# A change to a kernel

A Trainium2 kernel in raw Bass. Each change is traced through the code before it is run; then its result is given, and at the end why.

## The inputs

From the reference program:

~~~python
kernel_name = 'mk_early_fusion_d1_tok_img2048_r4_0b6e7c'
~~~

The reference program's inputs, by name, type and shape:

~~~text
x: float32 [8, 256, 64, 2]
txt: float32 [8, 128, 512]
L0_tok_log_dt: float32 [256]
L0_tok_B_ri: float32 [256, 64, 2]
L0_tok_inv_A_real: float32 [256, 64]
L0_tok_A_imag: float32 [256, 64]
L0_attn_Wq: float32 [512, 512]
L0_attn_Wk: float32 [128, 512]
L0_attn_Wv: float32 [128, 512]
L0_attn_Wo: float32 [512, 512]
L0_ffn_gate_w: float32 [64, 512]
L0_ffn_w_gate: float32 [64, 512, 352]
L0_ffn_w_up: float32 [64, 512, 352]
L0_ffn_w_down: float32 [64, 352, 512]
L0_ffn_sw_gate: float32 [512, 704]
L0_ffn_sw_up: float32 [512, 704]
L0_ffn_sw_down: float32 [704, 512]
~~~

## The kernel

This version passes the check below. Parts that the changes do not touch are left out, as marked.

~~~python
from contextlib import ExitStack
import numpy as np
import concourse.bass as bass
from concourse import mybir
F32 = mybir.dt.float32
F32R = mybir.dt.float32r
BF16 = mybir.dt.bfloat16
U32 = mybir.dt.uint32
ALU = mybir.AluOpType
ACT = mybir.ActivationFunctionType
AX = mybir.AxisListType
P = 128
# ... lines 13 to 15 left out
EARLY = 2
SHARED_UNITS = 15
class Arena:
    def __init__(self, nc, name, tensor, base):
        self.nc, self.name, self.tensor, self.base, self.views = nc, name, tensor, base, 0
    def view(self, offset, dims, dtype):
        assert offset + int(np.prod(dims)) <= self.tensor.shape[1]
        self.views += 1
        return self.nc.alloc_sbuf_tensor_at(f"{self.name}_view{self.views}", [P] + list(dims), dtype,
                                            offset=self.base + 4 * offset)[:]
def part(arena, offset, dims, dtype=F32):
    return arena.view(offset, dims, dtype)
class Shared:
    def __init__(self, arena, D, IS, SEQ):
        self.KC, self.NT, self.SEQ, self.D, self.IS = D // P, SEQ // P, SEQ, D, IS
# ... lines 31 to 49 left out
    def into_hidden(self, T, out, c, g):
        last = 3 * self.KC - 1
        for n in range(last + 1):
            k, (xa, wa) = n // 3, ((0, 0), (0, 1), (1, 0))[n % 3]
            m = T.matmul(out, self.gu[:, wa, g, k, self.SO[c]:self.SO[c] + self.SW[c]], self.x2[:, xa, k, :],
                         start=(n == 0), stop=(n == last))
        return m
    def out_of_hidden(self, T, out, s):
        last = 3 * self.SC - 1
        for n in range(last + 1):
            c, (xa, wa) = n // 3, ((0, 0), (0, 1), (1, 0))[n % 3]
            m = T.matmul(out, self.h[0:self.SW[c], xa, c, s * P:(s + 1) * P], self.d[0:self.SW[c], wa, c, :],
                         start=(n == 0), stop=(n == last))
        return m
class Late:
    def __init__(self, arena, KC, D, E, SEQ, CAP, I):
# ... lines 66 to 74 left out
        self.scatter = part(arena, n + E // 2, [E], U32)[0:CAP]
        self.after = n
# ... lines 77 to 81 left out
def load_gate_up(sp, place, w_gate, w_up, p, done):
    for e in range(2):
        for g, w in enumerate((w_gate, w_up)):
            sp.dma_start(place[:, e, g], w[2 * p + e].rearrange("(p k) i -> p k i", p=P)).then_inc(done, 16)
def load_down(sp, place, w_down, p, done):
    I = w_down.shape[1]
    full = I // P
    for e in range(2):
        sp.dma_start(place[:, e, 0:full, :], w_down[2 * p + e][0:full * P, :].rearrange("(c p) d -> p c d", p=P))\
            .then_inc(done, 16)
        sp.dma_start(place[0:I - full * P, e, full, :], w_down[2 * p + e][full * P:I, :]).then_inc(done, 16)
def state_space_phase(nc, x, log_dt, B_ri, inv_A_real, A_imag, ident_in, h_dram, bulk, arena, late,
# ... lines 94 to 101 left out
    with ExitStack() as ctx:
        def sb(name, shape, dt=F32):
            return ctx.enter_context(nc.sbuf_tensor(name, shape, dt))
        def ps(name, shape, dt=F32):
            return ctx.enter_context(nc.psum_tensor(name, shape, dt))
        def sem(name):
            return ctx.enter_context(nc.semaphore(name))
# ... lines 109 to 127 left out
        E = part(late.arena, 4096 + 2 * HALF * NA, [2, CH, HALF])
# ... lines 129 to 137 left out
        D = Wq.shape[1]
        KC = D // P
# ... lines 140 to 254 left out
        def _(dve):
            chain = [0]
            def link(ins):
                chain[0] += 1
                ins.then_inc(dve_step, 1)
                dve.wait_ge(dve_step, chain[0])
# ... lines 261 to 269 left out
            V.tensor_scalar(dr[:], xr[:], -1.0, 1.0, ALU.mult, ALU.add)
# ... lines 271 to 273 left out
            link(V.tensor_tensor(inv[:], inv[:], t2[:], ALU.add))
            link(V.reciprocal(inv[:], inv[:]))
            link(V.tensor_tensor(t1[:], t1[:], t2[:], ALU.add))
            link(V.tensor_scalar(t1[:], t1[:], -1.0, 1.0, ALU.mult, ALU.add))
# ... lines 278 to 287 left out
            link(V.tensor_tensor(t3[:], t3[:], xr[:], ALU.add))
# ... lines 289 to 303 left out
            def squared(re, im, a, b):
                V.tensor_tensor(wt[:, 0], a, b, ALU.add)
# ... lines 306 to 315 left out
            while n < NA:
# ... lines 317 to 327 left out
                link(V.tensor_tensor(o[1], o[1], t[1], ALU.add))
# ... lines 329 to 341 left out
            def sums(o, t):
                V.tensor_tensor(o[0], o[0], t[0], ALU.subtract)
                return V.tensor_tensor(o[1], o[1], t[1], ALU.add)
# ... lines 345 to 389 left out
        def _(pe):
            T = nc.tensor
            pe.wait_ge(x_in, 16 * 3)
            for r in range(2):
                for c in range(CH):
                    m = T.transpose(psT[:, 1 + 2 * r + c // 4, c % 4, :], C[:, c, :, :, r].rearrange("p s n -> p (s n)"),
# ... lines 396 to 398 left out
            for j in range(4):
                m = T.transpose(psT[:, 0, j, :], zg[:, j].rearrange("p s n -> p (s n)"), ident)
# ... lines 401 to 403 left out
            def weights_left(n):
                pe.wait_ge(w_hi_done, n + 1)
                wait(pe, w_lo_done, n)
                for k in range(KC):
                    ks = slice(k * P, (k + 1) * P)
                    T.matmul(psK[:, 2, ks], rows[:, n, ks], ident, start=True, stop=False)
                    m = T.matmul(psK[:, 2, ks], minus_one, halves(n)[0][:, k, :], start=False, stop=True)
                m.then_inc(w_left, 1)
            for n in range(NW + 1):
                wait(pe, w_hi_done, n - 1)
                for k in range(KC):
                    ks = slice(k * P, (k + 1) * P)
                    if n < NW:
                        m = T.transpose(psK[:, n % 2, ks], rows[:, n, ks], ident)
                    else:
                        m = T.transpose(psK[:, n % 2, k * NE:(k + 1) * NE], grow[:, ks], ident[0:NE, 0:NE])
# ... lines 420 to 424 left out
            for k in range(NCHUNK):
# ... lines 426 to 430 left out
                for i in range(HPB):
                    for t in range(4):
                        for s in range(2):
                            half = slice(64 * s, 64 * s + 64)
                            for g in range(2):
                                h = g * HPB + i
                                m = T.matmul(result_bank(k, s)[g * CA:(g + 1) * CA, i * STEP:(i + 1) * STEP],
# ... lines 438 to 440 left out
def shape_constants(B, SEQ, E, CAP):
    HD = 32
    NT = SEQ // P
# ... lines 444 to 449 left out
    return {
# ... lines 451 to 453 left out
        "upper": np.stack([(t[:, None] < t[None]).astype(np.float32), np.ones((P, P), np.float32)], axis=1),
# ... lines 455 to 459 left out
def wait(engine, semaphore, value):
    if type(value) is int and value <= 0:
        return
    engine.wait_ge(semaphore, value)
# ... lines 464 to 468 left out
def attention_phase(nc, h_dram, txt, tabs, WxT, WoT, gwT, acc, xrow, x2T_dram, slot_table, consts, bulk,
                    arena, experts, shared, staged, added, late, rows_in, staged1):
    (cos_in, sin_in, ident_in, upper_in, tok_in, slot_in) = tabs
    B, NA, S0, STEP = h_dram.shape
    D = NA * STEP
    SEQ = S0 + txt.shape[1]
    NT = SEQ // P
    KC = D // P
# ... lines 477 to 479 left out
    E, TOPK, CAP = 64, 6, 64
# ... lines 481 to 485 left out
    with ExitStack() as ctx:
        def sb(name, shape, dt=F32):
            return ctx.enter_context(nc.sbuf_tensor(name, shape, dt))
        def sem(name):
            return ctx.enter_context(nc.semaphore("at_" + name))
        ident = late.ident
        ones = sb("at_ones", [P, HD])
        upper = sb("at_upper", [P, 2, P], BF16)
# ... lines 494 to 526 left out
        def x2_of(d):
            return x2_last if d == B - 1 else x2_rows
# ... lines 529 to 541 left out
        base = sb("at_base", [P, E])
# ... lines 543 to 552 left out
        ps = ctx.enter_context(nc.psum_tensor("at_ps", [P, 8, 512], F32))
# ... lines 554 to 561 left out
        raw_scores, max_ready = sem("raw_scores"), sem("max_ready")
# ... lines 563 to 567 left out
        var2_ready, rstd2_ready, x2_ready = sem("var2_ready"), sem("rstd2_ready"), sem("x2_ready")
        x2_turned, x2T_ready, logits_ready, lg_copied = sem("x2_turned"), sem("x2T_ready"), sem("logits_ready"), sem("lg_copied")
        gmax_ready, gexp_ready, mask_ready = sem("gmax_ready"), sem("gexp_ready"), sem("mask_ready")
        pos_ready, pos_read, place_ready = sem("pos_ready"), sem("pos_read"), sem("place_ready")
        slot_rows_ready, score_rows, slots_ready = sem("slot_rows_ready"), sem("score_rows"), sem("slots_ready")
        h2_stored, x2_stored, x2T_stored, scattered = sem("h2_stored"), sem("x2_stored"), sem("x2T_stored"), [sem(f"scattered{i}") for i in range(2)]
        stats_step, row_step, route_step = sem("stats_step"), sem("row_step"), sem("route_step")
# ... lines 575 to 580 stand in the diff
        s_silu_done, s_mult_done = sem("s_silu_done"), sem("s_mult_done")
        s_hi_done, s_lo_done, so_ready = sem("s_hi_done"), sem("s_lo_done"), sem("so_ready")
        block = ctx.enter_context(nc.Block())
        SC, SW = shared.SC, shared.SW
        w_gate, w_up, w_down, sw_gate, sw_up, sw_down = experts
        pair_gu, pair_d = pair_places(bulk, KC, w_gate.shape[2], (w_gate.shape[2] + P - 1) // P, D)
        def piece(n):
            if n < 2 * KC:
                g, k = n // KC, n % KC
                return shared.gu_raw[:, 1, g, k, :], shared.gu[:, 0, g, k, :], shared.gu[:, 1, g, k, :]
            c = n - 2 * KC
            return shared.d_raw[0:SW[c], 1, c, :], shared.d[0:SW[c], 0, c, :], shared.d[0:SW[c], 1, c, :]
        PIECES = 2 * KC + SC
        PIECE_SLOT = {5 + n: (n,) for n in range(8)}
        def gate_bank(i, c):
# ... lines 596 to 601 stand in the diff
        HALF_UNITS = UNITS // 2
        RAW_FROM = NH // 2
        PER_SLOT = UNITS // (NH - RAW_FROM)
        Q_SLOT = {1: 0, 2: 1, 4: 2}
        KV_SLOT = {2: 0, 3: 1, 5: 2}
        OUT_FIRST = {9: 0, 10: 2, 12: 5, 13: 7, 14: 8, 15: 10}
        OUT_SECOND = {9: 1, 10: 3, 11: 4, 12: 6, 14: 9, 15: 11}
# ... lines 609 to 614 stand in the diff
        STACK = 16 * (2 * 6 + P // HD)
        def unit(u):
            half, v = u // HALF_UNITS, u % HALF_UNITS
            return half, v // 2 % NT, v // (2 * NT), 2 * half + v % 2
        def raw_units(b, n):
            if b == 0 and n < REP:
                return 0, range(HALF_UNITS + PER_SLOT * n, HALF_UNITS + PER_SLOT * (n + 1))
# ... lines 622 to 632 left out
        def _(sp):
            def rows_in(dst, b, done):
                for s in range(S0 // P):
                    sp.dma_start(dst[:, s, :].rearrange("p (a d) -> p a d", a=NA),
                                 h_dram[b, :, s * P:(s + 1) * P, :].rearrange("a p d -> p a d")).then_inc(done, 16)
                sp.dma_start(dst[:, S0 // P:NT, :], txt[b].rearrange("(s p) d -> p s d", p=P)).then_inc(done, 16)
# ... lines 639 to 653 left out
            def load_shared_weights():
                for done, count in ((q_ready, NT), (kv_ready, NT), (heads_turned, NTILE), (qb_ready, NTILE),
                                    (stacked[0], STACK), (stacked[1], STACK)):
                    sp.wait_ge(done, count * B)
                for g, w in enumerate((sw_gate, sw_up)):
                    sp.dma_start(shared.gu_raw[:, 1, g], w.rearrange("(k p) i -> p k i", p=P)).then_inc(w_staged[g], 16)
                sp.wait_ge(x2T_stored, 16 * (B - 3))
                shared_rows_in(0)
            def shared_rows_in(i):
                wait(sp, s_up_done, SC * i)
                sp.dma_start(shared.x2_raw[:, 1], x2T_dram[i]).then_inc(x2_in, 16)
            def store_turned(d):
# ... lines 666 to 674 stand in the diff
                    .then_inc(h2_stored, 16)
            rows_in(xn, 0, a_in)
            sp.dma_start(ident, ident_in).then_inc(ident_ok, 16)
            for dst, src in ((cos, cos_in), (sin, sin_in), (upf, upper_in),
                             (tokf[:], tok_in), (iota[:], slot_in[0]), (slot0[:], slot_in[1])):
                sp.dma_start(dst, src).then_inc(consts_in, 16)
            sp.wait_ge(ones_ok, 1)
            sp.dma_start(xrow[B * SEQ:B * SEQ + CAP, :], x2_rows[0:CAP, 0, :]).then_inc(pads_in, 16)
            sp.dma_start(acc[B * SEQ:B * SEQ + CAP, :], x2_rows[0:CAP, 0, 0:D]).then_inc(pads_in, 16)
            for b in ITERATIONS:
                nxt, main, prev, prev2, prev3 = flags(b)
# ... lines 686 to 692 left out
                if nxt and a + 1 < B:
                    sp.wait_ge(x_turned, KC * (a + 1))
                    rows_in(xn, a + 1, a_in)
                if b == 0:
                    sp.wait_ge(mrow_ready, 2)
                    stack_max(1)
                if prev:
                    wait(sp, h2_stored, 16 * c)
                    wait(sp, x2_ready, NT * c)
# ... lines 702 to 710 stand in the diff
                    wait(sp, scores_ready, NH * b + NH // 2)
                    stack(0)
                if nxt:
                    sp.wait_ge(mrow_ready, 2 * a + 1)
                    stack_max(0)
                if prev:
                    store_sums(c)
            sp.wait_ge(scores_ready, NH * B)
            for c in range(SC):
                sp.dma_start(shared.d_raw[0:SW[c], 1, c, :], sw_down[shared.SO[c]:shared.SO[c] + SW[c], :])\
                    .then_inc(w_staged[2], 16)
            sp.wait_ge(h2_stored, 16 * (B - 1))
            sp.wait_ge(x2_ready, NT * (B - 1))
            rows_in(hr, B - 1, r_in)
# ... lines 725 to 739 stand in the diff
            with nc.allow_non_contiguous_dma(reason="one word for each slot"):
                sp.dma_start(late.gather, slot_table.rearrange("(q c) a -> c (q a)", c=P)).then_inc(table_in, 16)
# ... lines 742 to 748 stand in the diff
            T = nc.tensor
            pe.wait_ge(ident_ok, 16)
            pe.wait_ge(ones_ok, 1)
            def product(out, xs, x_cols, ws, w_cols, steps=range(3 * KC)):
                for n in steps:
                    k, (xa, wa) = n // 3, ((0, 0), (0, 1), (1, 0))[n % 3]
                    m = T.matmul(out, xs[:, xa, k, x_cols], ws[:, wa, k, w_cols], start=(n == 0),
                                 stop=(n == 3 * KC - 1))
                return m
            def scores(b, h):
# ... lines 759 to 761 left out
                for kt in range(NT):
                    m = T.matmul(ps[:, kt, 0:SEQ], QT[:, NH + h // REP, kt * P:(kt + 1) * P], QT[:, h, :],
                                 start=True, stop=True)
                m.then_inc(scores_ready, 1)
            def values(G, q):
# ... lines 767 to 770 left out
                if q == 0:
                    pe.wait_ge(probs_ready, REP * (G + 1))
                    wait(pe, divide_step, DIVIDE_STEPS * (G - 1) + 1 if G else 0)
                    wait(pe, max_ready, 0 if G else UNITS)
# ... lines 775 to 777 left out
                for j in range(REP):
                    w = ones[:, :] if sums else vv[:, b % 3, kt, HD * g:HD * (g + 1)]
                    m = T.matmul(ps[HD * j:HD * (j + 1), 3 + sums, 0:SEQ], w, PT[:, (REP * G + j) % RING, kt, :],
# ... lines 781 to 785 left out
            def raw(a, u):
# ... lines 787 to 791 left out
                wait(pe, max_ready, UNITS * a + u - 1)
                T.matmul(ps[:, raw_bank(a, u), 0:SEQ], qb[:, r, s * P:(s + 1) * P], kb[:, g, :],
                         start=True, stop=True).then_inc(raw_scores, 1)
            def turn_x(a, k):
                if k == 0:
                    pe.wait_ge(xn_ready, NT * (a + 1))
                    wait(pe, max_ready, HALF_UNITS if a == 1 else UNITS * a)
                if k >= 2:
                    pe.wait_ge(xlo_ready, KC * a + k - 1)
                for s in range(NT):
                    m = T.transpose(ps[:, 5 + k % 2, s * P:(s + 1) * P], xn[:, s, k * P:(k + 1) * P], ident)
# ... lines 803 to 813 left out
            def turn_heads(a, i):
                r = (REP, 0, 1, 2, 3)[i]
                if i == 0:
                    pe.wait_ge(rope_q, NT * (a + 1))
                    pe.wait_ge(rope_add, NT * (a + 1))
                    pe.wait_ge(v_copied, NT * (a + 1))
# ... lines 820 to 826 stand in the diff
                m.then_inc(heads_turned, 1)
            def project_out(c, i, bank=7):
                s, piece = i // 4, i % 4
                if i == 0:
                    pe.wait_ge(ohi_ready, NKV * (c + 1))
                    pe.wait_ge(olo_ready, NKV * (c + 1))
                    if bank == 7:
                        wait(pe, pos_read, c)
                if piece == 0 and bank == 7:
                    wait(pe, h2_ready, NT * c + s)
                m = product(ps[:, bank, :], oTs, slice(s * P, (s + 1) * P), WoT, slice(0, D),
                            range(3 * KC // 4 * piece, 3 * KC // 4 * (piece + 1)))
                if piece == 3:
                    m.then_inc(proj_done, 1)
            def turn_x2(c, k, banks=(7,)):
                n = len(banks)
                if k == 0:
                    pe.wait_ge(x2_ready, NT * (c + 1))
                    pe.wait_ge(h2_ready, NT * (c + 1))
                wait(pe, x2T_ready, KC * c + k - n + 1 if k >= n else 0)
                for s in range(NT):
                    m = T.transpose(ps[:, banks[k % n], s * P:(s + 1) * P], x2_of(c)[:, s, k * P:(k + 1) * P], ident)
# ... lines 849 to 854 stand in the diff
                                     start=(k == 0), stop=(k == KC - 1))
                m.then_inc(logits_ready, 1)
            def places(d):
                pe.wait_ge(mask_ready, d + 1)
# ... lines 859 to 867 stand in the diff
                i, j = divmod(u, SHARED_UNITS)
                if j < 2 * SC:
                    c, g = divmod(j, 2)
                    N = SC * i + c
                    if u == 0:
                        pe.wait_ge(w_lo, 2 * KC)
                        pe.wait_ge(max_ready, UNITS * B)
# ... lines 875 to 882 left out
                    shared.into_hidden(T, ps[0:SW[c], gate_bank(i, c) + g, 0:SEQ], c, g)\
# ... lines 884 to 894 left out
                shared.out_of_hidden(T, ps[:, out_bank(s), :], s).then_inc(s_down_done, 1)
            for b in ITERATIONS:
                nxt, main, prev, prev2, prev3 = flags(b)
                a, c, d, e = b + 1, b - 1, b - 2, b - 3
                for n in range(NH):
# ... lines 900 to 903 left out
                    if prev2 and n == 3:
# ... lines 905 to 907 left out
                    if nxt and n == 0:
                        turn_x(a, 0)
                        turn_x(a, 1)
                    if nxt and n == 7:
                        turn_heads(a, 0)
                        turn_heads(a, 1)
# ... lines 914 to 922 stand in the diff
                    if prev and n in OUT_FIRST:
                        project_out(c, OUT_FIRST[n])
                    if nxt and n == 0:
                        turn_x(a, 2)
                        turn_x(a, 3)
                    for q in steps[1:2]:
                        values(G, q)
                    if nxt and n in KV_SLOT:
                        project_kv(a, KV_SLOT[n])
                    if prev2 and n == 2:
                        turn_x2(d, TURN_SLOT[n][0])
                    if nxt and n in Q_SLOT:
                        project_q(a, Q_SLOT[n])
                    if nxt and n == 7:
                        turn_heads(a, 3)
                        turn_heads(a, 4)
                    if prev2 and n in TURN_SLOT:
# ... lines 940 to 960 left out
            places(B - 2)
# ... lines 962 to 967 left out
            places(B - 1)
# ... lines 969 to 971 left out
        def _(act):
# ... lines 973 to 995 left out
            def x2_copied(d, k, bank=7):
                act.wait_ge(x2_turned, KC * d + k + 1)
                wait(act, x2T_stored, 16 * d)
                A.activation(x2T[:, k, :], ps[:, bank, 0:SEQ], ACT.Copy).then_inc(x2T_ready, 1)
            def logits_copied(d, bank=7):
# ... lines 1001 to 1003 left out
                A.activation(lg[:], ps[:, bank, 0:NT * E].rearrange("p (s e) -> p s e", s=NT), ACT.Copy)\
                    .then_inc(lg_copied, 1)
            def gate_exponentials(d):
                act.wait_ge(gmax_ready, d + 1)
                wait(act, score_rows, d)
                for s in range(NT):
                    A.activation(es[:, s, :], lg[:, s, :], ACT.Exp, bias=nm[:, s:s + 1],
                                 accum_out=ssum[:, s:s + 1]).then_inc(gexp_ready, 1)
            def normalised2(d):
# ... lines 1013 to 1015 left out
                else:
                    act.wait_ge(pads_in, 32)
                    wait(act, x2_stored, 16 * d)
                for s in range(NT):
                    A.activation(x2_of(d)[:, s, 0:D], hr[:, s, :], ACT.Identity, bias=shift2[:, s:s + 1],
                                 scale=rstd2[:, s:s + 1]).then_inc(x2_ready, 1)
# ... lines 1022 to 1046 left out
            A.activation(upper[:], upf, ACT.Copy).then_inc(consts_ok, 1)
            for b in ITERATIONS:
                nxt, main, prev, prev2, prev3 = flags(b)
                a, c, d, e = b + 1, b - 1, b - 2, b - 3
                for n in range(NH):
                    if main:
                        exponentials(b, n)
                    if nxt and n - 1 in KV_SLOT:
                        s = KV_SLOT[n - 1]
                        act.wait_ge(kv_ready, NT * a + s + 1)
                        act.wait_ge(rope_k, NT * a + s + 1)
                        if s == 0:
                            wait(act, pv_done, NKV * (a - 2))
                        A.activation(vv[:, a % 3, s, :], ps[:, 6, P:2 * P], ACT.Copy).then_inc(v_copied, 1)
                    if nxt and n in BF16_SLOT:
                        bf16_heads(a, BF16_SLOT[n])
                    if nxt and n == 0:
# ... lines 1064 to 1070 stand in the diff
                    if prev2 and n in TURN_SLOT:
                        x2_copied(d, TURN_SLOT[n][1])
                    for k in DIVIDED.get(n, ()):
                        if 0 <= NKV * b + k < NKV * B:
                            out_hi(NKV * b + k)
                    if nxt and n == 7:
                        for i in range(NTILE):
                            act.wait_ge(heads_turned, NTILE * a + i + 1)
                            if i == 0 and a >= 1:
                                act.wait_ge(stacked[1], STACK * a)
                            A.activation(qhi[:, (REP, 0, 1, 2, 3)[i], :], ps[:, 5 + i % 3, 0:SEQ], ACT.Copy)\
# ... lines 1082 to 1088 stand in the diff
                    if nxt and a + 1 < B and n >= NH - NT:
                        normalised(a + 1, n - (NH - NT))
                    if b == B - 1:
                        for m in PIECE_SLOT.get(n, ()):
                            weights_hi(m)
                        if n == 14:
                            shared_rows_hi(0)
# ... lines 1096 to 1108 left out
            gate_exponentials(B - 2)
# ... lines 1110 to 1120 left out
            gate_exponentials(B - 1)
# ... lines 1122 to 1133 left out
        def _(dve):
            V = nc.vector
            V.memset(mhalf[:], -0.5)
            V.memset(base[:], 0.0)
# ... lines 1138 to 1143 left out
            steps = {stats_step: 0, row_step: 0, route_step: 0, divide_step: 0}
            def link(ins, step):
                steps[step] += 1
                ins.then_inc(step, 1)
                dve.wait_ge(step, steps[step])
            def statistics(a):
# ... lines 1150 to 1159 left out
                V.tensor_scalar(ve[:], mv[:, :, 1], EPS, None, ALU.add).then_inc(var_ready, 1)
# ... lines 1161 to 1187 left out
            def row_maximum(a, u):
                half, s, r, g = unit(u)
                dve.wait_ge(raw_scores, UNITS * a + u + 1)
# ... lines 1191 to 1193 left out
                V.tensor_reduce(maxes[:, half, s, h:h + 1], ps[:, raw_bank(a, u), 0:SEQ], AX.X, ALU.max, negate=True)\
                    .then_inc(max_ready, 1)
            def max_row(a, half):
                dve.wait_ge(max_ready, UNITS * a + HALF_UNITS * (half + 1))
# ... lines 1198 to 1216 left out
            def residual(c, s, bank=7):
# ... lines 1218 to 1220 left out
                V.tensor_tensor(hr[:, s, :], hr[:, s, :], ps[:, bank, :], ALU.add).then_inc(h2_ready, 1)
            def statistics2(c):
# ... lines 1223 to 1230 left out
                V.tensor_scalar(ve2[:], mv2[:, :, 1], EPS, None, ALU.add).then_inc(var2_ready, 1)
            def routing(d, n):
                if n == 4:
                    dve.wait_ge(lg_copied, d + 1)
                    for s in range(NT):
                        ins = V.max(mx[:, s, :], lg[:, s, :])
                    link(ins, route_step)
                    V.tensor_scalar(nm[:], mx[:, :, 0], -1.0, None, ALU.mult).then_inc(gmax_ready, 1)
                    for s in range(NT):
                        ins = V.max_index(mi[:, s, :], mx[:, s, :], lg[:, s, :])
                    link(ins, route_step)
                    link(V.tensor_copy(mf[:], mi[:]), route_step)
                if n == 5:
                    for s in range(NT):
                        ins = V.tensor_tensor(
                            hot[:, s * TOPK:(s + 1) * TOPK, :],
                            iota[:, :].rearrange("p (a e) -> p a e", a=1).to_broadcast([P, TOPK, E]),
                            mf[:, s, 0:TOPK].rearrange("p (k a) -> p k a", a=1).to_broadcast([P, TOPK, E]), ALU.is_equal)
                    link(ins, route_step)
                    ranks = hot[:].rearrange("p (s k) e -> p s k e", s=NT)
                    third = TOPK // 2
                    link(V.tensor_tensor(threes, ranks[:, :, 0:third], ranks[:, :, third:TOPK], ALU.add), route_step)
                    link(V.tensor_tensor(mask[:], threes[:, :, 0], threes[:, :, 1], ALU.add), route_step)
# ... lines 1254 to 1270 stand in the diff
                link(V.tensor_reduce(sf[:], hv[:], AX.X, ALU.add), route_step)
                wait(dve, scattered[e % 2], 16 * SCATTERS * (e // 2))
                V.tensor_copy(si[:, e % 2], sf[:])
                link(V.tensor_copy(toki[:, e % 2], tokf[:]), route_step)
                link(V.tensor_scalar(tokf[:], tokf[:], float(SEQ), None, ALU.add), route_step)
                dve.sem_inc(slots_ready, 1)
            def shared_rows_lo(i):
# ... lines 1278 to 1286 left out
            for b in ITERATIONS:
                nxt, main, prev, prev2, prev3 = flags(b)
                a, c, d, e = b + 1, b - 1, b - 2, b - 3
                for n in range(NH):
# ... lines 1291 to 1296 left out
                        residual(c, RESIDUAL_SLOT[n])
                    if nxt and a + 1 < B and n == 4:
                        statistics(a + 1)
                    if nxt and n == 0:
                        for k in range(KC):
                            x_lo(a, k)
# ... lines 1303 to 1310 stand in the diff
                        rope(a, Q_SLOT[n - 1], 5, NH, q_ready, rope_q)
# ... lines 1312 to 1319 stand in the diff
                        invert_sums(NKV * b + n // REP - 1)
                    for u in units[4:]:
                        row_maximum(of, u)
                    if nxt and n in (NH * 3 // 4 - 1, NH - 1) and (a > 0 or n < NH - 1):
                        max_row(a, (n - RAW_FROM) // REP)
                    if b == 0 and n == REP - 1:
                        max_row(0, 1)
                    if b == B - 1:
                        for m in PIECE_SLOT.get(n, ()):
# ... lines 1329 to 1331 left out
                        if n == 9:
                            slots(d)
# ... lines 1334 to 1357 left out
            mult_shared(0, 0)
            lo_shared(0, 0)
            routing(B - 2, 4)
            mult_shared(0, 1)
            lo_shared(0, 1)
            routing(B - 2, 5)
# ... lines 1364 to 1369 stand in the diff
            weights_lo(2 * KC)
            weights_lo(2 * KC + 1)
            routing(B - 1, 4)
            routing(B - 1, 5)
# ... lines 1374 to 1379 stand in the diff
                weights_lo(m)
            slots(B - 1)
            for s in range(NT):
                out_shared(0, s)
                if s == 0:
                    shared_rows_lo(1)
# ... lines 1386 to 1394 left out
        def _(pool):
# ... lines 1396 to 1404 left out
            def rope_sum(a, s):
                pool.wait_ge(rope_q, NT * a + s + 1)
                pool.wait_ge(rope_k, NT * a + s + 1)
                G.tensor_tensor(r1[:, s], r1[:, s], r2[:, s % 2], ALU.add).then_inc(rope_add, 1)
# ... lines 1409 to 1412 left out
            def places(d):
                pool.wait_ge(place_ready, d + 1)
                G.tensor_tensor(pos, pos, wide(slot0), ALU.add).then_inc(slot_step, 1)
                pool.wait_ge(slot_step, 2 * d + 1)
                G.tensor_tensor(pos, pos, over, ALU.add).then_inc(slot_step, 1)
                pool.wait_ge(slot_step, 2 * d + 2)
                for s in range(NT):
                    ks = slice(s * TOPK, (s + 1) * TOPK)
                    ins = G.tensor_tensor(hv[:, ks, :], hot[:, ks, :], pos[:, s:s + 1, :].to_broadcast([P, TOPK, E]),
                                          ALU.mult)
                ins.then_inc(slot_rows_ready, 1)
# ... lines 1424 to 1428 left out
            def scatter(e, first, last):
                pool.wait_ge(slots_ready, e + 1)
                for m in range(first, last):
                    G.indirect_dma_start(slot_table, bass.IndirectOffsetOnAxis(ap=si[:, e % 2, m:m + 1], axis=0),
                                         toki[:, e % 2, m // TOPK:m // TOPK + 1], None, bounds_check=NSLOT - 1,
                                         oob_is_err=False, compute_op=ALU.bypass).then_inc(scattered[e % 2], 16)
            def add_shared(i):
                pool.wait_ge(so_ready, NT * (i + 1))
                pool.wait_ge(h2_stored, 16 * (B - 1))
                for half in range(2):
                    cols = slice(half * D // 2, (half + 1) * D // 2)
                    wait(pool, added[half], 16 * i)
                    G.dma_start(acc[i * SEQ:(i + 1) * SEQ, cols].rearrange("(s p) d -> p s d", p=P),
                                shared.so[:, :, cols], accum_op=ALU.add).then_inc(added[half], 16)
            inverse_deviation(0)
            for b in ITERATIONS:
                nxt, main, prev, prev2, prev3 = flags(b)
                a, c, d, e = b + 1, b - 1, b - 2, b - 3
                for n in range(NH):
                    for k in DIVIDED.get(n, ()):
                        if 0 <= NKV * b + k < NKV * B:
                            out_lo(NKV * b + k)
                    if nxt and n - 1 in KV_SLOT:
# ... lines 1452 to 1458 stand in the diff
                    if prev3 and b < B - 1 and n >= RAW_FROM:
                        first = SCATTERS * (n - RAW_FROM) // (NH - RAW_FROM)
                        last = SCATTERS * (n - RAW_FROM + 1) // (NH - RAW_FROM)
# ... lines 1462 to 1469 stand in the diff
                out_lo(N)
            inverse_deviation2(B - 2)
            out_lo(NKV * B - 1)
            scatter(B - 3, SCATTERED_LAST, SCATTERS)
            inverse_deviation2(B - 1)
            places(B - 2)
            scatter(B - 2, 0, SCATTERS // 2)
            places(B - 1)
            scatter(B - 2, SCATTERS // 2, SCATTERS)
            scatter(B - 1, 0, SCATTERS // 2)
# ... lines 1480 to 1485 stand in the diff
                                     bass.IndirectOffsetOnAxis(ap=late.gather[:, p:p + 1], axis=0))\
                    .then_inc(rows_in[p], 16)
def shared_chunks(IS):
    SC = (IS + P - 1) // P
    SW = [IS // SC + (1 if c < IS % SC else 0) for c in range(SC)]
    return SC, SW, [sum(SW[:c]) for c in range(SC)]
def experts_phase(nc, acc, xrow, x2T_dram, slot_table, w_gate, w_up, w_down, bulk, shared, staged, added,
                  late, rows_in, staged1):
    E, D, I = w_gate.shape
    NSEQ, _, KC, SEQ = x2T_dram.shape
    CAP = slot_table.shape[0] // E
    T = NSEQ * SEQ
    NT = SEQ // P
# ... lines 1499 to 1504 left out
    UNITS = SHARED_UNITS * (NSEQ - EARLY)
    gap_units = {}
    unit_body = []
    for u in range(UNITS):
        n = max(0, (u - AHEAD) * (PAIRS - 1) * GAPS // (UNITS - AHEAD))
# ... lines 1510 to 1516 left out
    for p in range(PAIRS + 2):
        order += [("pair", p - 2, e) for e in range(2)] if p >= 2 else []
        order += [("shared", sequence(u)[0]) for u in range(UNITS)
                  if sequence(u)[1] == SHARED_UNITS - 1 and min(unit_body[u] + 1, PAIRS + 1) == p]
    acc_halves = acc.rearrange("t (h d) -> (t h) d", h=2)
    rank = {add: EARLY - 1 + n for n, add in enumerate(order)}
    with ExitStack() as ctx:
        def sb(name, shape, dt=F32):
            return ctx.enter_context(nc.sbuf_tensor(name, shape, dt))
        def sem(name):
            return ctx.enter_context(nc.semaphore(name))
        ident, gather_all, scatter_all, xg = late.ident, late.gather, late.scatter, late.rows
# ... lines 1529 to 1538 left out
        ps = ctx.enter_context(nc.psum_tensor("mo_ps", [P, 8, 512], F32))
# ... lines 1540 to 1570 left out
        def _(sp):
            for p in range(2, PAIRS):
                j = p % 2
                for u in range(UNITS - SHARED_UNITS):
                    i, step = sequence(u)
                    if step == 2 * SC - 1 and max(unit_body[u] + 2, 2) == p:
# ... lines 1577 to 1583 left out
        def _(pe):
            M = nc.tensor
            def shared_unit(u):
                i, step = sequence(u)
                first = i == EARLY
                before = NT * (i - EARLY - 1)
                if step < 2 * SC:
                    c, g = divmod(step, 2)
                    n = SC * (i - EARLY) + c
                    if step == 0 and not first:
                        pe.wait_ge(x2hi_ready, i - EARLY)
                        pe.wait_ge(x2lo_ready, i - EARLY)
                    if step < 3 and not first:
                        pe.wait_ge(so_ready, before + (1, 3, 2)[step])
# ... lines 1598 to 1604 left out
                s = step - 2 * SC
# ... lines 1606 to 1648 left out
        def _(act):
# ... lines 1650 to 1653 left out
            def after_unit(u):
                i, step = sequence(u)
                c, g = divmod(step, 2)
                n = SC * (i - EARLY) + c
                if step < 2 * SC and g == 0:
# ... lines 1659 to 1662 left out
                if step < 2 * SC and g == 1:
# ... lines 1664 to 1668 left out
                if step == 2 * SC + 1 and i + 1 < NSEQ:
# ... lines 1670 to 1686 left out
        def _(dve):
# ... lines 1688 to 1692 left out
            def mult_shared(u):
                i, step = sequence(u)
                c = step // 2
# ... lines 1696 to 1701 left out
            def lo_shared(u):
                i, step = sequence(u)
                c = step // 2
# ... lines 1705 to 1708 left out
            def out_shared(u):
                i, step = sequence(u)
                s = step - 2 * SC
# ... lines 1712 to 1717 left out
            def after_unit(u, multiplied=False):
                if u is None:
                    return
                i, step = sequence(u)
# ... lines 1722 to 1725 left out
                if step >= 2 * SC:
                    out_shared(u)
                if step == 2 * SC + 1 and i + 1 < NSEQ:
                    split_x2(i + 1)
            for half in range(2):
                V.tensor_scalar(scatter_half[:, half, :], scatter_all[:], 2.0, float(half), ALU.mult, ALU.add)\
# ... lines 1732 to 1734 left out
            for p in range(PAIRS):
# ... lines 1736 to 1741 left out
                after_unit(gap_units.get((p, 0)))
# ... lines 1743 to 1747 left out
                if is_up(gap_units.get((p, 1))):
# ... lines 1749 to 1753 left out
                after_unit(gap_units.get((p, 1)), multiplied=True)
                after_unit(gap_units.get((p, 2)))
# ... lines 1756 to 1760 left out
        def _(pool):
            G = nc.gpsimd
            def add_pair(p):
                for e in range(2):
                    for half in range(2):
# ... lines 1766 to 1768 left out
                        G.indirect_dma_start(acc_halves, bass.IndirectOffsetOnAxis(ap=scatter_half[:, half, 2 * p + e:2 * p + e + 1], axis=0),
                                             y[:, p % 2, e, cols], None, compute_op=ALU.add).then_inc(added[half], 16)
            def add_shared(i):
                wait(pool, so_ready, NT * (i - EARLY + 1))
                for half in range(2):
                    cols = slice(half * D // 2, (half + 1) * D // 2)
                    wait(pool, added[half], 16 * rank["shared", i])
                    G.dma_start(acc[i * SEQ:(i + 1) * SEQ, cols].rearrange("(s p) d -> p s d", p=P),
                                shared.so[:, :, cols], accum_op=ALU.add).then_inc(added[half], 16)
            pool.wait_ge(halves_ready, 2)
            for p in range(PAIRS + 2):
                if p + 2 < PAIRS:
                    wait(pool, rows_turned, p)
                    wait_apart(pool, wcol_ready, p, carried)
                    G.indirect_dma_start(xg[:, (p + 2) % 3, :], None, xrow,
# ... lines 1784 to 1787 left out
                for add in order:
                    if add[0] == "pair" and add[1] == p - 2 and add[2] == 0:
                        add_pair(p - 2)
                    if add[0] == "shared" and add[1] >= EARLY and min(unit_body[SHARED_UNITS * (add[1] - EARLY + 1) - 1] + 1, PAIRS + 1) == p:
                        add_shared(add[1])
# ... lines 1793 to 1797 left out
def build(nc, a, out):
    B, S0, _, _ = a["x"].shape
    S1, D = a["txt"].shape[1:]
    SEQ = S0 + S1
    E = a["L0_ffn_gate_w"].shape[0]
    CAP = out.shape[0] - B * SEQ
    KC = D // P
    STEP = 64
    h = nc.dram_tensor("tokens_h", (B, D // STEP, S0, STEP), F32).ap()
    xrow = nc.dram_tensor("rows_scores", (B * SEQ + CAP, D + E), F32).ap()
# ... lines 1808 to 1810 left out
    with ExitStack() as outer:
# ... lines 1812 to 1814 left out
        arena = Arena(nc, "arena", outer.enter_context(nc.sbuf_tensor("arena", [P, ARENA], F32)), start)
# ... lines 1816 to 1824 left out
        places = Shared(arena, D, shared[0].shape[1], SEQ)
        with ExitStack() as ctx:
# ... lines 1827 to 1834 left out
            attention_phase(nc, h, a["txt"], [a[w] for w in ("cos", "sin", "ident", "upper", "tok", "slot")],
                            WxT, WoT, gwT, out, xrow, x2T, table, a["empty"], bulk,
                            arena, experts + shared, places, staged, added, late, rows_in, staged1)
        experts_phase(nc, out, xrow, x2T, table, *experts, bulk, places, staged, added, late, rows_in, staged1)
def kernel(**inputs):
# ... lines 1840 to 1842 left out
    B, S0 = inputs["x"].shape[:2]
    SEQ = S0 + inputs["txt"].shape[1]
    D = inputs["txt"].shape[2]
    CAP = 64
# ... lines 1847 to 1855 left out
~~~

## The check

Each version is built for the chip and then run in the instruction-level simulator with its race detector on. The run must end, and the outputs must be finite and agree with the reference within bounds. A version can fail by a data race, a semaphore race, a deadlock, NaN or inf, wrong values, a read of memory that it has not written, or a refusal by the build. The simulator fills memory that was never written with NaN and refuses most reads of bytes that still belong to an earlier tile.

## Change 1, to the kernel above

~~~diff
--- before.py
+++ after.py
@@ -575,6 +575,7 @@
         rstd_step, rstd_step2, slot_step = sem("rstd_step"), sem("rstd_step2"), sem("slot_step")
         w_staged = [sem(f"w_staged{i}") for i in range(3)]
         w_hi, w_lo = sem("w_hi"), sem("w_lo")
+        scores_stored = sem("scores_stored")
         pads_in, table_in, carried = sem("pads_in"), sem("table_in"), sem("carried")
         x2_in, x2hi_ready, x2lo_ready = sem("x2_in"), sem("x2hi_ready"), sem("x2lo_ready")
         s_gate_done, s_up_done, s_down_done = sem("s_gate_done"), sem("s_up_done"), sem("s_down_done")
@@ -596,6 +597,8 @@
             return (5, 3)[(i + c) % 2]
         def out_bank(s):
             return (2, 5, 2)[s]
+        def place_bank(d):
+            return 6 if d == B - 4 else 7
         def wide(t):
             return t[:, :].rearrange("p (a e) -> p a e", a=1).to_broadcast([P, NT, E])
         UNITS = NH * NT
@@ -609,6 +612,8 @@
         RESIDUAL_SLOT = {11: 0, 14: 1}
         VALUE_STEPS = {0: (0, 1), 1: (2, 3), 2: (4,), 3: (5,)}
         TURN_SLOT = {2: (0, 1), 3: (2, 3)}
+        ROUTE_SLOT = {2: (5,), 3: (6,), 4: (7,)}
+        LAST_ROUTE_SLOT = {0: (4, 5), 1: (6,), 3: (7,)}
         DIVIDED = {0: (-4, -3), 1: (-2,), 5: (-1,)}
         DIVIDE_STEPS = 3
         BF16_SLOT = {8: 2, 9: 3, 10: 4}
@@ -666,9 +671,13 @@
                 sp.wait_ge(x2T_ready, KC * (d + 1))
                 sp.dma_start(x2T_dram[d], x2T[:]).then_inc(x2T_stored, 16)
             def store_rows(d):
+                sp.wait_ge(x2_ready, NT * (d + 1))
+                sp.dma_start(xrow[d * SEQ:(d + 1) * SEQ, 0:D].rearrange("(s p) d -> p s d", p=P),
+                             x2_of(d)[:, :, 0:D]).then_inc(x2_stored, 16)
+            def store_scores(d):
                 sp.wait_ge(score_rows, d + 1)
-                sp.dma_start(xrow[d * SEQ:(d + 1) * SEQ, :].rearrange("(s p) d -> p s d", p=P), x2_of(d))\
-                    .then_inc(x2_stored, 16)
+                sp.dma_start(xrow[d * SEQ:(d + 1) * SEQ, D:D + E].rearrange("(s p) d -> p s d", p=P),
+                             x2_of(d)[:, :, D:D + E]).then_inc(scores_stored, 16)
             def store_sums(c):
                 sp.wait_ge(h2_ready, NT * (c + 1))
                 sp.dma_start(acc[c * SEQ:(c + 1) * SEQ, :].rearrange("(s p) d -> p s d", p=P), hr[:])\
@@ -702,9 +711,15 @@
                     rows_in(hr, c, r_in)
                 if b == B - 1:
                     load_shared_weights()
+                if prev3 and not nxt:
+                    store_scores(e)
                 if prev2:
                     store_turned(d)
                     store_rows(d)
+                if prev3 and nxt:
+                    store_scores(e)
+                if prev2 and not nxt:
+                    store_scores(d)
                 if nxt:
                     sp.wait_ge(qhi_ready, NTILE * (a + 1))
                     sp.wait_ge(qlo_ready, NTILE * (a + 1))
@@ -725,15 +740,18 @@
             store_turned(B - 2)
             store_sums(B - 1)
             store_rows(B - 2)
+            store_scores(B - 2)
             sp.wait_ge(pv_done, NKV * B)
             load_gate_up(sp, pair_gu, w_gate, w_up, 0, staged)
             store_turned(B - 1)
             store_rows(B - 1)
+            store_scores(B - 1)
             shared_rows_in(1)
             sp.wait_ge(proj_done, NT * B)
             load_gate_up(sp, late.gu, w_gate, w_up, 1, staged1)
             load_down(sp, late.d, w_down, 1, staged1)
             sp.wait_ge(x2_stored, 16 * B)
+            sp.wait_ge(scores_stored, 16 * B)
             load_down(sp, pair_d, w_down, 0, staged)
             for done in scattered:
                 sp.wait_ge(done, 16 * SCATTERS * B // 2)
@@ -742,7 +760,7 @@
                 sp.dma_start(late.scatter, slot_table.rearrange("(e c) a -> c (e a)", c=CAP)).then_inc(table_in, 16)
             for i in range(2, EARLY + 1):
                 shared_rows_in(i)
-            for done in (h2_stored, x2_stored, x2T_stored):
+            for done in (h2_stored, x2_stored, x2T_stored, scores_stored):
                 sp.wait_ge(done, 16 * B)
         @block.tensor
         def _(pe):
@@ -820,7 +838,7 @@
                 if i >= 3:
                     pe.wait_ge(qlo_ready, NTILE * a + i - 2)
                 if i == 2:
-                    wait(pe, pos_read, a - 2)
+                    wait(pe, lg_copied, a - 2)
                     wait(pe, max_ready, UNITS if a == 1 else 0)
                 for s in range(NT):
                     m = T.transpose(ps[:, 5 + i % 3, s * P:(s + 1) * P], r1[:, s, r, :], ident)
@@ -849,6 +867,8 @@
                 m.then_inc(x2_turned, 1)
             def logits(d, bank=7):
                 pe.wait_ge(x2T_ready, KC * (d + 1))
+                if d < B - 3:
+                    wait(pe, pos_read, d)
                 for s in range(NT):
                     for k in range(KC):
                         m = T.matmul(ps[:, bank, s * E:(s + 1) * E], x2T[:, k, s * P:(s + 1) * P], gwT[:, k, :],
@@ -859,9 +879,15 @@
                 if d == 0:
                     pe.wait_ge(consts_ok, 1)
                 wait(pe, pos_read, d)
+                if d < B - 4:
+                    pe.wait_ge(x2T_ready, KC * (d + 2))
+                if d == B - 4:
+                    pe.wait_ge(max_ready, UNITS * B)
+                if d == B - 3:
+                    pe.wait_ge(lg_copied, d + 1)
                 for s in range(NT + 1):
                     for q in range(min(s, NT - 1) + 1):
-                        m = T.matmul(ps[:, 7, 256 + s * E:256 + (s + 1) * E], upper[:, 0 if q == s else 1, :],
+                        m = T.matmul(ps[:, place_bank(d), 256 + s * E:256 + (s + 1) * E], upper[:, 0 if q == s else 1, :],
                                      mask[:, q, :], start=(q == 0), stop=(q == min(s, NT - 1)))
                 m.then_inc(pos_ready, 1)
             def shared_unit(u):
@@ -914,9 +940,11 @@
                         turn_heads(a, 2)
                     for q in steps[0:1]:
                         values(G, q)
-                    if prev2 and n == 4:
+                    if prev3 and n == (4 if nxt else 2):
+                        places(e)
+                    if prev2 and n == (6 if nxt else 4):
                         logits(d)
-                    if prev2 and n == 6:
+                    if prev2 and not nxt and n == 6:
                         places(d)
                     for u in units[2:4]:
                         raw(of, u)
@@ -1064,7 +1092,7 @@
                         for k in range(KC):
                             act.wait_ge(x_turned, KC * a + k + 1)
                             A.activation(xT[:, 0, k, :], ps[:, 5 + k % 2, 0:SEQ], ACT.Copy).then_inc(xhi_ready, 1)
-                    if prev2 and n == 4:
+                    if prev2 and n == (6 if nxt else 4):
                         logits_copied(d)
                     if prev2 and n in TURN_SLOT:
                         x2_copied(d, TURN_SLOT[n][0])
@@ -1082,7 +1110,9 @@
                                 .then_inc(qhi_ready, 1)
                             if i in (1, 2):
                                 bf16_heads(a, i - 1)
-                    if prev2 and n == 5:
+                    if prev3 and n == (2 if nxt else 1):
+                        gate_exponentials(e)
+                    if prev2 and not nxt and n == 5:
                         gate_exponentials(d)
                     if prev2 and n == 1:
                         normalised2(d)
@@ -1254,17 +1284,19 @@
                     V.tensor_tensor(mask[:], mask[:], threes[:, :, 2], ALU.add).then_inc(mask_ready, 1)
                 if n == 6:
                     dve.wait_ge(gexp_ready, NT * (d + 1))
+                    wait(dve, scores_stored, 16 * d)
                     link(V.reciprocal(rsum[:], ssum[:]), route_step)
                     for s in range(NT):
                         ins = V.tensor_scalar(x2_of(d)[:, s, D:D + E], es[:, s, :], rsum[:, s:s + 1], None, ALU.mult)
                     ins.then_inc(score_rows, 1)
-                if n == 6:
+                if n == 7:
                     dve.wait_ge(pos_ready, d + 1)
                     dve.wait_ge(score_rows, d + 1)
-                    pp = ps[:, 7, 256:256 + NT * E].rearrange("p (s e) -> p s e", s=NT)
+                    pp = ps[:, place_bank(d), 256:256 + NT * E].rearrange("p (s e) -> p s e", s=NT)
                     link(V.tensor_tensor(pos, pp, wide(base), ALU.add), route_step)
                     V.tensor_scalar(over, pos, float(CAP), 65536.0, ALU.is_ge, ALU.mult).then_inc(place_ready, 1)
-                    link(V.tensor_tensor(base[:], base[:], ps[:, 7, 256 + NT * E:256 + (NT + 1) * E], ALU.add), route_step)
+                    link(V.tensor_tensor(base[:], base[:], ps[:, place_bank(d), 256 + NT * E:256 + (NT + 1) * E], ALU.add),
+                         route_step)
                     dve.sem_inc(pos_read, 1)
             def slots(e):
                 dve.wait_ge(slot_rows_ready, e + 1)
@@ -1303,8 +1335,8 @@
                     if prev2 and n == 0:
                         residual(d, NT - 1)
                         statistics2(d)
-                    if prev3 and n == 1:
-                        slots(e)
+                    if prev3 and nxt and n == 1:
+                        routing(e, 4)
                     if nxt and n - 1 in KV_SLOT:
                         rope(a, KV_SLOT[n - 1], 6, NKV, kv_ready, rope_k)
                     if nxt and n - 1 in Q_SLOT:
@@ -1312,8 +1344,14 @@
                     if nxt and n == 7:
                         for i in range(NTILE):
                             q_lo(a, i)
-                    if prev2:
-                        routing(d, n)
+                    if prev3:
+                        for step in (ROUTE_SLOT if nxt else LAST_ROUTE_SLOT).get(n, ()):
+                            routing(e, step)
+                    if prev3 and n == (7 if nxt else 4):
+                        slots(e)
+                    if prev2 and not nxt:
+                        for step in {4: (4,), 5: (5,), 6: (6, 7)}.get(n, ()):
+                            routing(d, step)
                     for u in units[2:4]:
                         row_maximum(of, u)
                     if n % REP == REP - 2:
@@ -1364,6 +1402,7 @@
             mult_shared(0, 2)
             lo_shared(0, 2)
             routing(B - 2, 6)
+            routing(B - 2, 7)
             slots(B - 2)
             mult_shared(0, 3)
             lo_shared(0, 3)
@@ -1374,6 +1413,7 @@
             mult_shared(0, 4)
             lo_shared(0, 4)
             routing(B - 1, 6)
+            routing(B - 1, 7)
             mult_shared(0, 5)
             lo_shared(0, 5)
             for m in range(2 * KC + 2, PIECES):
@@ -1452,7 +1492,9 @@
                         rope_sum(a, KV_SLOT[n - 1])
                     if nxt and a + 1 < B and n == 4:
                         inverse_deviation(a + 1)
-                    if prev2 and n == 7:
+                    if prev3 and n == (5 if nxt else 3):
+                        places(e)
+                    if prev2 and not nxt and n == 7:
                         places(d)
                     if prev2 and n == 0:
                         inverse_deviation2(d)
@@ -1462,8 +1504,8 @@
                         for m in range(first, last):
                             pool.wait_ge(max_ready, UNITS * a + 1 + UNITS * m // SCATTERS)
                             scatter(e, m, m + 1)
-                    if b == B - 1 and 2 <= n < 8:
-                        scatter(e, 3 * (n - 2), 3 * (n - 1))
+                    if b == B - 1 and 4 <= n < 10:
+                        scatter(e, 3 * (n - 4), 3 * (n - 3))
                     if b == B - 1 and 10 <= n < 10 + SCATTERED_LAST // 2:
                         scatter(d, 2 * (n - 10), 2 * (n - 9))
             for N in range(NKV * B - 4, NKV * B - 1):
@@ -1480,6 +1522,7 @@
             add_shared(0)
             scatter(B - 1, SCATTERS // 2, SCATTERS)
             pool.wait_ge(x2_stored, 16 * B)
+            pool.wait_ge(scores_stored, 16 * B)
             wait_apart(pool, table_in, 32, carried)
             for p in range(2):
                 G.indirect_dma_start(late.rows[:, p, :], None, xrow,
~~~

### Trace

1. The diff, in order.
- New semaphore `scores_stored`.
- New `place_bank(d)`: PSUM bank 6 for d == B-4, else 7.
- New tables `ROUTE_SLOT` and `LAST_ROUTE_SLOT`.
- SP: `store_rows` now sends columns 0:D after `x2_ready`. The new `store_scores` sends D:D+E after `score_rows`. Calls of `store_scores` and final waits are added.
- PE: `turn_heads` (i == 2, bank 7) waits on `lg_copied` instead of `pos_read`. `logits` gains a `pos_read` wait. `places` gains waits and uses `place_bank`. `places(e)` goes to n=4 (n=2 in the last trip) and `logits(d)` to n=6 (n=4 in the last trip).
- ACT: `logits_copied` moves to n=6, and `gate_exponentials(e)` runs at n=2 (last trip n=1).
- DVE: routing step 6 is split into 6 and 7, and routing of e replaces routing of d, except in the last trip, which does both. `slots` moves.
- Pool: `places` and `scatter` slots move, and there is a final `scores_stored` wait.

2. Trip numbering. The code gives `a, c, d, e = b + 1, b - 1, b - 2, b - 3`. The body of `flags` is left out; the uses fit range tests on a, b, c, d and e, so `nxt` is false only at b = B-1. Before the change, trip b routed d = b-2. Now a trip with `nxt` routes e = b-3, and the last trip routes B-4 and B-3. The tail routes B-2 and B-1, so every index is routed once.

3. `store_rows` and `store_scores`. Could `normalised2(d)` overwrite `x2_rows` while `turn_x2` still reads index d-1? ACT waits `x2_stored` 16*d. On SP, `store_turned(d)` stands before `store_rows(d)` and waits `x2T_ready` KC*(d+1), so the transposes of an index finish before its rows are sent. The score columns are disjoint from 0:D, and the new `wait(dve, scores_stored, 16 * d)` protects their rewriting. That wait also serializes the score DMAs, so 16*d cannot be met by a later DMA's partial increments, a hazard the Trainium skill's DMA page describes for one semaphore shared by two DMAs in flight. Closed.

4. Scratch tiles. Is `hot` rewritten before Pool has read it? `routing(e, 5)` runs at n=2. `slots(e-1)`, which waits `slot_rows_ready`, ran at n=7 of the previous trip. In the last trip `slots(B-4)` at n=4 precedes `routing(B-3, 5)` at n=5. `mask` is covered by the `pos_ready` wait in step 7, and `nm` and `ssum` by `gexp_ready` and `score_rows`. The waits inside `logits_copied` that protect `lg` are left out.

5. Bank 6 for d = B-4. `places(B-4)` at n=2 of the last trip waits `max_ready` UNITS*B, so the row maxima are finished. Its DVE readers are linked, and `shared_unit(0)`, which uses banks 5 and 6, waits `w_lo` 2*KC, incremented on DVE from n=5 on. The reads at n=3 come first. Closed.

6. `pos_read` counts. The only increment is `dve.sem_inc(pos_read, 1)` at the end of routing step 7, so after index e is routed the count is e+1. Its PE waits are checked one at a time.
- `logits(d)`: `wait(pe, pos_read, d)` at n=6. `places(e)` at n=4 and routing (e,7) on DVE at n=4 give e+1 = d. Met.
- `places(e)`: needs e, reached in the preceding trip. Met.
- `turn_heads`: formerly `wait(pe, pos_read, a - 2)`, a count of b-1. It is now `lg_copied` a-2 = b-1 = d+1, provided by `logits_copied(d)` at n=6. Met before n=7.
- `project_out(c, i, bank=7)`: its lines are printed and not in the diff. With i == 0 it still has `if bank == 7:` and `wait(pe, pos_read, c)`.

7. Is the wait in `project_out` still reachable? The call is `if prev and n in OUT_FIRST: project_out(c, OUT_FIRST[n])`, and `OUT_FIRST = {9: 0, ...}`, so i = 0 falls at n=9 with the default bank 7. It asks for c = b-1. The old code routed d in the same trip at n=6, giving d+1 = b-1, which met it. The new code has only e+1 = b-2 by then. The count is one short.

8. First trips by hand, with `nxt` true.
- b=1: c=0, and `wait` skips a value of 0. Passes.
- b=2: c=1 and e=-1, so `prev3` is false. `places`, `routing` and `gate_exponentials` do not run for any index in this trip. PE at n=9 waits `pos_read >= 1`, with the count 0.
- The first increment needs routing (0,7) on DVE at n=4 of b=3, which waits `pos_ready` 1. `pos_ready` is incremented by `places(0)` on PE at n=4 of b=3, behind the blocked instruction.
PE waits for DVE, and DVE waits for a later PE instruction. No other line increments either semaphore.

9. Could another path free it? A middle trip, b=5, asks for 4 with 3 available, the same shortfall. Only the last trip (b = B-1) has both indices routed before n=9: B-3 routed gives B-2 = c. For b=2 to be the last trip B would have to be 3, but the new `place_bank` and `d < B - 4` lines are laid out for more indices. B must exceed 3 for the index B-4 to exist.

10. Remaining places. SP's `store_scores(e)` waits for DVE n=3, before any SP work it blocks, and in the last trip `store_scores(B-4)` waits for DVE n=1. Pool's last-trip scatter begins at n=4, where DVE's `slots(B-4)` also runs. The tail runs step 7 after step 6 for both final indices, and the final gathers wait on both `x2_stored` and `scores_stored`.

11. Weighing. No unordered access was established among the new reads and writes. The stale wait `wait(pe, pos_read, c)` in `project_out` holds on every schedule, since it depends only on counts and program order. The forecast is a hang on the tensor queue in trip b=2 at n=9, before any output is compared.

Verdict before the run: it deadlocks (chance of passing: 3 in 100).

### Result

The version deadlocked.

~~~text
DeadlockException: Deadlock detected!
simulate(): machine quiescent with 18 timeline(s) still parked — deadlock:
  core 0 I-10147: parked on SemWait { wait: SyncWait { sync_type: semaphore, id: 166, ant_name: Some("at_ohi_ready"), wait_mode: sem_ge_imm, wait_value: Some(9), wait_reg: None }, receive_overhead_ns: 35 }
  core 0 I-1926: parked on SemWait { wait: SyncWait { sync_type: semaphore, id: 159, ant_name: Some("at_mrow_ready"), wait_mode: sem_ge_imm, wait_value: Some(7), wait_reg: None }, receive_overhead_ns: 0 }
  core 0 I-3582: parked on SemWait { wait: SyncWait { sync_type: semaphore, id: 182, ant_name: Some("at_pos_read"), wait_mode: sem_ge_imm, wait_value: Some(1), wait_reg: None }, receive_overhead_ns: 12 }
  core 0 I-6923: parked on SemWait { wait: SyncWait { sync_type: semaphore, id: 160, ant_name: Some("at_scores_ready"), wait_mode: sem_ge_imm, wait_value: Some(43), wait_reg: None }, receive_overhead_ns: 8 }
  core 0 I-8449: parked on SemWait { wait: SyncWait { sync_type: semaphore, id: 157, ant_name: Some("at_raw_scores"), wait_mode: sem_ge_imm, wait_value: Some(155), wait_reg: None }, receive_overhead_ns: 7 }
[cut]
~~~

## Trying a fix

Steps 7 and 8 found this fault: I-3582, parked on `at_pos_read` for 1, is the wait in `project_out(1, 0)` at b=2. A repair must ask for `c - 1` while `nxt` holds, and keep `c` from c = B-2 on.

~~~diff
--- before.py
+++ after.py
@@ -850,5 +850,5 @@
                     pe.wait_ge(olo_ready, NKV * (c + 1))
                     if bank == 7:
-                        wait(pe, pos_read, c)
+                        wait(pe, pos_read, c if c >= B - 2 else c - 1)
                 if piece == 0 and bank == 7:
                     wait(pe, h2_ready, NT * c + s)
~~~

At b=2 the wait becomes 0 and is skipped; in later trips with `nxt` it asks for e+1, posted at n=4. Bank 7 stays guarded: `turn_heads` has already waited for `lg_copied` to reach c, and `logits(d)` for `pos_read` to reach d. The last trip routes B-3 at n=6, so c = B-2 is met before n=9. The risk is a left-out wait, in `logits_copied` or the tail, that the moved slots upset. Chance of passing: 86 in 100.

The patched version passed the check.

The run confirms that the wait can now be met; the patched version was not run on a chip. It cures the fault and gives up no part of the change. "A repair must ask for `c - 1`" is false: while `nxt` holds, `logits(d)` has already waited for d = c-1, so a smaller value would serve too. A wait on `lg_copied` beside it would state the guard of the logits in `project_out` itself.

## Why change 1 failed

A wait can be met only if its count is reachable by increments that do not depend on work queued behind it on the same engine; this follows from in-order queues and the code's counts. Before the change, routing d at n=6 gave d+1 = c, so the wait at n=9 was met, and bank 7's position sums had been read before the projection overwrote them.

By the code, a chip would hang too: the unsatisfiable semaphore wait is a cause the Trainium skill's page on debugging hangs names.

The trace in hindsight. The forecast was right. Steps 6 to 8 decided it: they kept the unchanged wait beside the moved increment. One side remark is false: step 5 says "`shared_unit(0)`, which uses banks 5 and 6"; `gate_bank(0, 0) + g` gives that unit bank 5, and unit 1 bank 6. The finding does not rest on it. Step 8 names the vector wait on `pos_ready`, which trip 2 never reaches; the message's `at_raw_scores` 155 is likely where that queue parks. Step 2 infers `flags`, whose body is left out, and step 9 infers B; the parked values of trip 2 support the first. The bank and store checks of steps 3, 5 and 10 are borne out only by the patched version's simulator run.

To carry over. When a change moves the increment of a semaphore later, within a trip or to a later one, recompute the count at every wait on it, including waits in functions the diff does not touch, starting with the first trip where the value is nonzero.
